# Overlapping the second layer norm and the FFN start with the attention tail: new SBUF and PSUM overlays, split statistics, reordered engine programs

A Trainium2 kernel in raw Bass, reviewed for correctness before it was run.

## The reference

~~~python
import numpy as np
import jax
import jax.numpy as jnp
def _softmax(x, axis=-1):
    return jax.nn.softmax(x, axis=axis)
def _gelu(x):
    return jax.nn.gelu(x, approximate=True)
def _silu(x):
    return jax.nn.silu(x)
def _sigmoid(x):
    return jax.nn.sigmoid(x)
def _layernorm(x, axis=-1, eps=1e-05):
    m = jnp.mean(x, axis=axis, keepdims=True)
    v = jnp.var(x, axis=axis, keepdims=True)
    return (x - m) / jnp.sqrt(v + eps)
def _scatter_add(tgt, idx, src, axis=0):
    return tgt.at[idx].add(src)
def _segment_sum(src, seg, n):
    return jax.ops.segment_sum(src, seg, n)
kernel_name = 'mk_xattn_ffn_d1_seqx_r8_21a750'
def setup_inputs(seed: int=0):
    np.random.seed(seed)
    _w = jnp.asarray
    def _rec_inputs():
        import jax
        import jax.numpy as jnp
        _rk = jax.random.key(seed)
        x = 7.22e-05 + 1 * jax.random.normal(jax.random.fold_in(_rk, 1), (16, 128, 256), jnp.float32)
        _lenS = 128 - jax.random.randint(jax.random.fold_in(_rk, 7), (16,), 0, max(1, 128 // 4) + 1, jnp.int32)
        _lenS2 = 128 - jax.random.randint(jax.random.fold_in(_rk, 8), (16,), 0, max(1, 128 // 4) + 1, jnp.int32)
        _ctx_2048P = jax.random.normal(jax.random.fold_in(_rk, 11), (16, 16, 256), jnp.float32)
        _ctx_2048c = jax.random.dirichlet(jax.random.fold_in(_rk, 511), 0.3 * jnp.ones((16,), jnp.float32), (16, 128))
        _ctx_2048t = jnp.einsum('bsk,bkd->bsd', _ctx_2048c, _ctx_2048P)
        _ctx_2048t = _ctx_2048t * jax.lax.rsqrt(jnp.mean(jnp.square(_ctx_2048t)) + 1e-12) * 0.953939
        ctx_2048 = 4.13588e-05 + 0.999923 * (_ctx_2048t + 0.3 * jax.random.normal(jax.random.fold_in(_rk, 611), (16, 128, 256), jnp.float32))
        return (x, ctx_2048)
    x, ctx_2048 = _rec_inputs()
    def _L0_xattn_setup():
        import jax, jax.numpy as jnp
        import numpy as np
        import math
        EMBED = 256
        HEADS = 32
        GROUPS = 8
        GROUP_HEADS = HEADS // GROUPS
        HEAD_DIM = EMBED // HEADS
        B, S = (4, 128)
        key = jax.random.key(seed)
        ks = jax.random.split(key, 8)
        sc = 0.02
        return {'q': jax.random.normal(ks[0], (B, S, EMBED), jnp.float32), 'k': jax.random.normal(ks[1], (B, S, EMBED), jnp.float32), 'v': jax.random.normal(ks[2], (B, S, EMBED), jnp.float32), 'Wq': jax.random.normal(ks[3], (EMBED, EMBED), jnp.float32) * sc, 'Wk': jax.random.normal(ks[4], (GROUPS * HEAD_DIM, EMBED), jnp.float32) * sc, 'Wv': jax.random.normal(ks[5], (GROUPS * HEAD_DIM, EMBED), jnp.float32) * sc, 'Wfc': jax.random.normal(ks[6], (EMBED, EMBED), jnp.float32) * sc, 'bfc': jnp.zeros((EMBED,), jnp.float32)}
    _L0_xattn_all = _L0_xattn_setup()
    _L0_xattn_in = {k: v for k, v in _L0_xattn_all.items() if k in ('Wq', 'Wk', 'Wv', 'Wfc', 'bfc')}
    del _L0_xattn_all
    def _L0_ffn_setup():
        import jax, jax.numpy as jnp
        import numpy as np
        TOP_K = 4
        key = jax.random.key(seed)
        ks = jax.random.split(key, 8)
        B, S, D, E, H, HS = (2, 256, 256, 16, 128, 512)
        scaled = lambda k, shape, fan: jax.random.normal(k, shape, jnp.float32) * fan ** (-0.5)
        return {'x': jax.random.normal(ks[0], (B, S, D), jnp.float32), 'w_router': scaled(ks[1], (D, E), D), 'we1': scaled(ks[2], (E, D, H), D), 'we3': scaled(ks[3], (E, D, H), D), 'we2': scaled(ks[4], (E, H, D), H), 'ws1': scaled(ks[5], (D, HS), D), 'ws3': scaled(ks[6], (D, HS), D), 'ws2': scaled(ks[7], (HS, D), HS)}
    _L0_ffn_all = _L0_ffn_setup()
    _L0_ffn_in = {k: v for k, v in _L0_ffn_all.items() if k in ('w_router', 'we1', 'we3', 'we2', 'ws1', 'ws3', 'ws2')}
    del _L0_ffn_all
    return {'x': x, 'ctx_2048': ctx_2048, 'L0_xattn_Wq': _L0_xattn_in['Wq'], 'L0_xattn_Wk': _L0_xattn_in['Wk'], 'L0_xattn_Wv': _L0_xattn_in['Wv'], 'L0_xattn_Wfc': _L0_xattn_in['Wfc'], 'L0_xattn_bfc': _L0_xattn_in['bfc'], 'L0_ffn_w_router': _L0_ffn_in['w_router'], 'L0_ffn_we1': _L0_ffn_in['we1'], 'L0_ffn_we3': _L0_ffn_in['we3'], 'L0_ffn_we2': _L0_ffn_in['we2'], 'L0_ffn_ws1': _L0_ffn_in['ws1'], 'L0_ffn_ws3': _L0_ffn_in['ws3'], 'L0_ffn_ws2': _L0_ffn_in['ws2']}
def reference(x, ctx_2048, L0_xattn_Wq, L0_xattn_Wk, L0_xattn_Wv, L0_xattn_Wfc, L0_xattn_bfc, L0_ffn_w_router, L0_ffn_we1, L0_ffn_we3, L0_ffn_we2, L0_ffn_ws1, L0_ffn_ws3, L0_ffn_ws2):
    import jax
    import jax.numpy as jnp
    def _L0_xattn_ref(q, k, v, Wq, Wk, Wv, Wfc, bfc):
        import jax, jax.numpy as jnp
        import numpy as np
        import math
        EMBED = 256
        HEADS = 32
        GROUPS = 8
        GROUP_HEADS = HEADS // GROUPS
        HEAD_DIM = EMBED // HEADS
        B, S = (4, 128)
        N, S_, _ = q.shape
        qh = (q @ Wq.T).reshape(N, S_, HEADS, HEAD_DIM).transpose(0, 2, 1, 3)
        kh = (k @ Wk.T).reshape(N, S_, GROUPS, HEAD_DIM).transpose(0, 2, 1, 3)
        vh = (v @ Wv.T).reshape(N, S_, GROUPS, HEAD_DIM).transpose(0, 2, 1, 3)
        kh = jnp.repeat(kh, GROUP_HEADS, axis=1)
        vh = jnp.repeat(vh, GROUP_HEADS, axis=1)
        score = jnp.einsum('bhqd,bhkd->bhqk', qh, kh) / math.sqrt(HEAD_DIM)
        attn = jax.nn.softmax(score, axis=-1)
        out = jnp.einsum('bhqk,bhkd->bhqd', attn, vh)
        out = out.transpose(0, 2, 1, 3).reshape(N, S_, EMBED)
        return out @ Wfc.T + bfc
    def _L0_ffn_ref(x, w_router, we1, we3, we2, ws1, ws3, ws2):
        import jax, jax.numpy as jnp
        import numpy as np
        TOP_K = 4
        B, S, D = x.shape
        T = B * S
        E = w_router.shape[1]
        xt = x.reshape(T, D)
        probs = jax.nn.softmax(xt @ w_router, axis=-1)
        top_w, top_i = jax.lax.top_k(probs, TOP_K)
        top_w = top_w / jnp.sum(top_w, axis=-1, keepdims=True)
        cw = jnp.zeros((T, E), xt.dtype).at[jnp.arange(T)[:, None], top_i].add(top_w)
        g = jax.nn.silu(jnp.einsum('td,edh->teh', xt, we1)) * jnp.einsum('td,edh->teh', xt, we3)
        g = g * cw[:, :, None]
        moe_out = jnp.einsum('teh,ehd->td', g, we2)
        shared = jax.nn.silu(xt @ ws1) * (xt @ ws3) @ ws2
        k = TOP_K
        out = shared / (k + 1) + moe_out * (k / (k + 1))
        return out.reshape(B, S, D)
    x = x + _L0_xattn_ref(_layernorm(x, axis=-1), ctx_2048, ctx_2048, L0_xattn_Wq, L0_xattn_Wk, L0_xattn_Wv, L0_xattn_Wfc, L0_xattn_bfc)
    x = x + _L0_ffn_ref(_layernorm(x, axis=-1), L0_ffn_w_router, L0_ffn_we1, L0_ffn_we3, L0_ffn_we2, L0_ffn_ws1, L0_ffn_ws3, L0_ffn_ws2)
    return x
_drawn_inputs = setup_inputs
def setup_inputs(seed=0):
    import zlib
    import numpy as np
    out = dict(_drawn_inputs(seed))
    spreads = {'L0_xattn_bfc': (0.0, 0.1)}
    factors = {'L0_xattn_Wq': 8.0, 'L0_xattn_Wk': 8.0}
    for name, (base, spread) in spreads.items():
        noise = np.random.default_rng([zlib.crc32(name.encode()), seed]).standard_normal(out[name].shape)
        drawn = base * np.exp(spread * noise) if base else spread * noise
        out[name] = jnp.asarray(drawn.astype(out[name].dtype))
    for name, factor in factors.items():
        out[name] = (out[name] * factor).astype(out[name].dtype)
    return out
~~~

## The kernel before

This version passed the check below.

Parts that the change does not touch are left out, as marked.

~~~python
import concourse.bass as bass
from concourse import mybir
from contextlib import ExitStack
P = 128
D = 256
KC = D // P
NB = 16
S = 128
T = NB * S
HD = 8
GROUPS, GH = 8, 4
HEADS = GROUPS * GH
QUADS = 4
HALVES = GROUPS // QUADS
PARTS = 3
GROUP_ROWS = QUADS * HD
ROWS = PARTS * GROUP_ROWS
SCALE = 1.0 / HD ** 0.5
EPS = 1e-5
CH = 512
NC = T // CH
CT = CH // P
E = 16
TOP = 4
SHARED = 4
UNITS = SHARED + E
WU = 3 * D
EARLY = 6
QCOLS = HALVES * GH * S
STACKS = 4
PAIRS = GROUPS // 2
PR = PAIRS
QR = 2
VW = 32
GR = 3
SR = 4
LATE = 3
def build(nc, x, ctxT, WqT, WkT, WvT, WfcT, bfc, wr, W, out):
    f32, f32r, f16, bf16 = mybir.dt.float32, mybir.dt.float32r, mybir.dt.float16, mybir.dt.bfloat16
    ALU, ACT, AX = mybir.AluOpType, mybir.ActivationFunctionType, mybir.AxisListType.X
    q_dram = nc.dram_tensor("q_scratch", [ROWS, HALVES * GH, T], f32, kind="Internal").ap()
    cw_dram = nc.dram_tensor("share_scratch", [E, T], f32, kind="Internal").ap()
    x_t = x.rearrange("(b p) d -> p b d", p=P)
    out_t = out.rearrange("(b p) d -> p b d", p=P)
    ctx_t = ctxT.rearrange("(k p) t -> p k t", p=P)
    def weight_view(w):
        return w.rearrange("(k p) n -> p k n", p=P)
    with ExitStack() as ctx:
        def sb(name, shape, dt, where=ctx):
            return where.enter_context(nc.sbuf_tensor(name, shape, dt))
        def sem(name):
            return ctx.enter_context(nc.semaphore(name))
# ... lines 53 to 55 left out
        mv = sb("mv", [P, NB, 2], f32)
        rstd = sb("rstd", [P, NB], f32)
        var = sb("var", [P, NB], f32)
        root = sb("root", [P, NB], f32)
        warm = sb("warm", [P, 1], f32)
        shift = sb("shift", [P, NB], f32)
        newton = sb("newton", [P, NB], f32)
        wr_raw = sb("wr_raw", [P, KC, E], f32)
        wr_cut = sb("wr_cut", [P, KC, 2, E], f32r)
        pair = sb("pair", [2 * E, E], f32)
        raw = [sb(f"raw{i}", [P, WU], f32) for i in range(2)]
        Wu = [sb(f"W{u}", [P, 2, WU], f32r) for u in range(EARLY)]
        att = ExitStack()
        with att:
            wq = sb("wq", [P, KC, D], f32, att)
            wk = sb("wk", [P, KC, HALVES * ROWS], f32, att)
            wv = sb("wv", [P, KC, GROUPS * HD], f32, att)
            wfc = sb("wfc", [P, KC, D], f32, att)
            bias = sb("bias", [P, D], f32, att)
            cT = sb("cT", [P, KC, T], f32, att)
            xn = sb("xn", [P, CT, D], f32, att)
            xT = sb("xT", [P, KC, CH], f32, att)
            qhl = [sb(f"qhl{c}", [P, HALVES, 2, CH], f32r, att) for c in range(QR)]
            kst = sb("kst", [P, HALVES, T], f32r, att)
            minus_hi = sb("minus_hi", [P, 1], f32, att)
            in_part = sb("in_part", [P, PARTS, QUADS], f32, att)
            own = sb("own", [P, QUADS], f32, att)
            vres = sb("vres", [P, CT, GROUPS, HD], f32, att)
            V3 = sb("V3", [P, NB, GROUPS, VW], bf16, att)
            qs = [sb(f"qs{i}", [P, QCOLS], f32r, att) for i in range(STACKS)]
            ks = [sb(f"ks{i}", [P, QUADS, HALVES, S], f32r, att) for i in range(STACKS)]
            p32 = [sb(f"p32_{i}", [P, 2 * GH * S], f32, att) for i in range(PR)]
            phi = [sb(f"phi_{i}", [P, 2 * GH * S], f16, att) for i in range(PR)]
            plo = [sb(f"plo_{i}", [P, 2 * GH * S], f16, att) for i in range(PR)]
            mx = [sb(f"mx{i}", [P, QUADS, HALVES, GH], f32, att) for i in range(STACKS)]
            mrow = [sb(f"mrow{i}", [HEADS, P], f32r, att) for i in range(STACKS)]
            rden = sb("rden", [P, HEADS // 2], f32, att)
            osum = sb("osum", [P, HEADS // 2, HD], f32, att)
            O = sb("O", [P, D], f32, att)
            OT = sb("OT", [P, KC, P], f32, att)
        ex = ExitStack()
        with ex:
            Wu += [sb(f"W{u}", [P, 2, WU], f32r, ex) for u in range(EARLY, UNITS - LATE)]
            x2hi = sb("x2hi", [P, KC, T], f32r, ex)
            x2lo = sb("x2lo", [P, KC, T], f32r, ex)
            cwT = sb("cwT", [E, T], f32, ex)
            shares = [sb(f"shares{i}", [P, CH], f32, ex) for i in range(SR)]
            h = [sb(f"h{i}", [P, CH], f32, ex) for i in range(2)]
            ghi = [sb(f"ghi{i}", [P, CH], f32r, ex) for i in range(GR)]
            glo = [sb(f"glo{i}", [P, CH], f32r, ex) for i in range(GR)]
            router = ExitStack()
            with router:
                xn2 = [sb(f"xn2_{i}", [P, CT, D], f32, router) for i in range(2)]
                lg = sb("lg", [P, NB, E], f32, router)
                pr = sb("pr", [P, NB, E], f32, router)
                above = sb("above", [P, NB, E], f32, router)
                tie = sb("tie", [P, NB, E], f32, router)
                rank = [sb("rank", [P, NB, E], f32, router), lg]
                top8 = sb("top8", [P, NB, 8], f32, router)
                cw = sb("cw", [P, NB, E], f32, router)
                one = sb("one", [P, NB, 1], f32, router)
            Wu += [sb(f"W{u}", [P, 2, WU], f32r, ex) for u in range(UNITS - LATE, UNITS)]
        logitsT = [xn2[c // 2][0:2 * E, 2 * (c % 2):2 * (c % 2) + 2, :].rearrange("p t d -> p (t d)") for c in range(NC)]
        ysb = [raw[m][:, 0:CH] for m in range(KC)]
        def banks(shapes):
            with ExitStack() as here:
                return [here.enter_context(nc.psum_tensor(name, shape, f32)) for name, shape in shapes]
        psQ0, psQ1, psT, psK, psV = banks([("psQ0", [P, CH]), ("psQ1", [P, CH]), ("psT", [P, KC, CH]),
                                           ("psK", [ROWS, CH]), ("psV", [P, 2 * CT, GROUPS * HD])])
        psQ = [psQ0, psQ1]
        psST0, psST1, psO, psM, psS0, psS1 = banks([
            ("psST0", [P, 2 * GH * S]), ("psST1", [P, 2 * GH * S]), ("psO", [P, HEADS // 2, VW]), ("psM", [P, 2 * D]),
            ("psS0", [P, GH * S]), ("psS1", [P, GH * S])])
        psS, psST = [psS0, psS1], [psST0, psST1]
        psH0, psH1, psG0, psG1, psC0, psC1, psY0, psY1 = banks([
            (name, [P, CH]) for name in ("psH0", "psH1", "psG0", "psG1", "psC0", "psC1", "psY0", "psY1")])
        psH, psG, psC, psY = [psH0, psH1], [psG0, psG1], [psC0, psC1], [psY0, psY1]
        x2_banks = [psC, psY]
        x_in = [sem(f"x_in{c}") for c in range(NC)]
        ctx_in = [sem(f"ctx_in{c}") for c in range(NC)]
        wq_in, wk_in, wv_in, wfc_in, bias_in, wr_in = (sem(n) for n in (
            "wq_in", "wk_in", "wv_in", "wfc_in", "bias_in", "wr_in"))
        raw_in = [sem(f"raw_in{i}") for i in range(2)]
        ident_zero, ident_made, fill_made = sem("ident_zero"), sem("ident_made"), sem("fill_made")
        ks_zero, ks_ready, ks_made = sem("ks_zero"), sem("ks_ready"), sem("ks_made")
        ks_other_made, own_made = sem("ks_other_made"), sem("own_made")
        part_ones, part_made = sem("part_ones"), sem("part_made")
        dve_steps = sem("dve_steps")
        warm_made, var_made, root_made = sem("warm_made"), sem("var_made"), sem("root_made")
        rstd_made = sem("rstd_made")
        xn_made, xT_psum, xT_made = sem("xn_made"), sem("xT_psum"), sem("xT_made")
        k_psum, v_psum, q_psum = sem("k_psum"), sem("v_psum"), sem("q_psum")
# ... lines 148 to 179 left out
        def batches(eng, body, peeled=1):
            for b in range(peeled):
                body(b, b % STACKS, b // STACKS)
            with eng.Fori(0, (NB - STACKS) // STACKS) as i:
                for u in range(peeled, STACKS + peeled):
                    body(STACKS * i + u, u % STACKS, i + u // STACKS)
            for b in range(NB - STACKS + peeled, NB):
                body(b, b % STACKS, b // STACKS)
        CUTS = ((0, 1), (2, 3), (4, 5), ())
        Q_PART, K_PART = (0, 1, 0), (0, 0, 1)
        def first(b):
            return known(b) and b == 0
        def last(b):
            return known(b) and b == NB - 1
        def slot_after(slot, turn, by):
            return (slot + by) % STACKS, turn + (slot + by) // STACKS
        def exists(b):
            return not known(b) or 0 <= b < NB
        STACKED = 16 * PARTS * HALVES
        def g_slot_used(n, u):
            return n - (GR - 1) if u >= GR else n - (UNITS % GR) + 1 if u < UNITS % GR else n - (UNITS % GR) - GR + 1
        block = ctx.enter_context(nc.Block())
        @block.sync
        def _(sp):
            for c in range(NC):
                cs, bs = slice(c * CH, (c + 1) * CH), slice(c * CT, (c + 1) * CT)
                sp.dma_start(cT[:, :, cs], ctx_t[:, :, cs]).then_inc(ctx_in[c], 16)
                sp.dma_start(xres[:, bs, :], x_t[:, bs, :]).then_inc(x_in[c], 16)
            sp.dma_start(bias[:], bfc.partition_broadcast(P)).then_inc(bias_in, 16)
            sp.dma_start(wfc[:], weight_view(WfcT)).then_inc(wfc_in, 16)
            sp.dma_start(wr_raw[:], weight_view(wr)).then_inc(wr_in, 16)
            def load_stack(b, slot):
                sp.dma_start(qs[slot][0:ROWS, :].bitcast(f32).rearrange("p (g t) -> p g t", t=S),
                             q_dram.rearrange("p g (b t) -> p g b t", t=S)[:, :, bass.ds(b, 1), :]
                             .rearrange("p g b t -> p g (b t)")).then_inc(stack_in[slot], 16)
            def store(c, part):
                for half in range(HALVES):
                    sp.dma_start(q_dram[part * GROUP_ROWS:(part + 1) * GROUP_ROWS, half * GH:(half + 1) * GH,
                                        c * CH:(c + 1) * CH].rearrange("r j t -> j r t"),
                                 qhl[c % QR][:, half, Q_PART[part], :].bitcast(f32)).then_inc(stacked[c], 16)
            def load_row(b, slot):
                sp.wait_ge(row_made, b + 1)
                sp.dma_start(qs[slot][ROWS:ROWS + QUADS, :].bitcast(f32), mrow[slot][:].bitcast(f32))\
                  .then_inc(row_in[slot], 16)
            for c in range(NC):
                if c == NC - 1:
                    sp.wait_ge(fill_made, STACKS)
                    load_row(0, 0)
                sp.wait_ge(q_hi_made, HALVES * (c + 1))
                for part in (0, 2):
                    store(c, part)
                sp.wait_ge(q_lo_made, HALVES * (c + 1))
                store(c, 1)
                if c == 0:
                    sp.wait_ge(stacked[0], STACKED)
                    for b in range(STACKS):
                        load_stack(b, b)
            def sp_batch(b, slot, turn):
                if not first(b):
                    load_row(b, slot)
                if first(b):
                    for c in range(1, NC):
                        sp.wait_ge(stacked[c], STACKED)
                elif exists(b + STACKS - 1):
                    sp.wait_ge(st_psum, PAIRS * b)
                    load_stack(b + STACKS - 1, (slot + STACKS - 1) % STACKS)
            batches(sp, sp_batch)
            def store_out(c):
                bs = bass.ds(c * CT, CT)
                sp.wait_ge(final, 2 * (c + 1))
                sp.dma_start(out_t[:, bs, :], xres[:, bs, :]).then_inc(stored, 16)
            def load_shares(c, es):
                for e in es:
                    wait(sp, prod_done, UNITS * c + SHARED + e + 1 - (SR if e >= SR else SR + SHARED))
                    sp.dma_start(shares[e % SR][:], cw_dram[e, :][bass.ds(c * CH, CH)].partition_broadcast(P))\
                      .then_inc(share_in[e % SR], 16)
            for c in range(NC):
                cs = slice(c * CH, (c + 1) * CH)
                sp.wait_ge(cwT_made, c + 1)
                sp.dma_start(cw_dram[:, cs], cwT[:, cs]).then_inc(cw_stored[c], 16)
                if c == 0:
                    sp.wait_ge(cw_stored[0], 16)
                    load_shares(0, range(SR))
            load_shares(0, range(SR, E))
            for c in range(1, NC):
                sp.wait_ge(cw_stored[c], 16)
            with sp.Fori(1, NC) as c:
                load_shares(c, range(SR))
                store_out(c - 1)
                load_shares(c, range(SR, E))
            store_out(NC - 1)
            sp.wait_ge(stored, 16 * NC)
        @block.scalar
        def _(act):
            act.dma_start(wk[:], weight_view(WkT)).then_inc(wk_in, 16)
            act.dma_start(wv[:], weight_view(WvT)).then_inc(wv_in, 16)
            act.dma_start(wq[:], weight_view(WqT)).then_inc(wq_in, 16)
            def roots(c, bs):
                act.wait_ge(var_made, c + 1)
                act.activation(root[:, bs], var[:, bs], ACT.Sqrt).then_inc(root_made, 1)
            act.wait_ge(warm_made, 1)
            act.activation(warm[:], warm[:], ACT.Sqrt)
            def high_k(c, half):
                act.wait_ge(k_psum, HALVES * c + half + 1)
                act.activation(kst[0:ROWS, half, c * CH:(c + 1) * CH], psK[:], ACT.Copy).then_inc(k_hi_made, 1)
            def norm_x(c):
                act.wait_ge(rstd_made, c + 1)
                wait(act, xT_psum, c)
                for t in range(CT):
                    b = c * CT + t
                    act.activation(xn[:, t, :], xres[:, b, :], ACT.Identity, bias=shift[:, b:b + 1],
                                   scale=rstd[:, b:b + 1]).then_inc(xn_made, 1)
            def high_w(u):
                act.wait_ge(raw_in[u % 2], 16 * (u // 2 + 1))
                act.activation(Wu[u][:, 0, :], raw[u % 2][:], ACT.Copy).then_inc(w_hi, 1)
            def block_keys(b, slot):
                for quad in range(QUADS - 1, QUADS):
# ... lines 297 to 300 left out
            for c in range(NC):
# ... lines 302 to 305 left out
                wait(act, q_psum, 2 * c)
                act.activation(xT[:], psT[:], ACT.Copy).then_inc(xT_made, 1)
                if c + 1 < NC:
                    roots(c + 1, slice((c + 1) * CT, (c + 2) * CT))
# ... lines 310 to 312 left out
                for half in range(HALVES):
                    act.wait_ge(q_psum, 2 * c + half + 1)
                    if half == 0 and c >= QR:
                        act.wait_ge(stacked[c - QR], STACKED)
                    act.activation(qhl[c % QR][:, half, 0, :], psQ[half][:], ACT.Copy).then_inc(q_hi_made, 1)
                for u in CUTS[c]:
                    high_w(u)
                if c == 0:
                    act.wait_ge(own_made, 1)
                    act.wait_ge(k_lo_made, HALVES)
                if c < 2:
                    block_keys(c, c)
            act.wait_ge(k_lo_made, HALVES * NC)
            def act_oT(b):
                act.wait_ge(oT_psum, b + 1)
                act.activation(OT[:].rearrange("p k t -> p (k t)"), psM[:, 0:D], ACT.Copy).then_inc(oT_made, 1)
            def act_batch(b, slot, turn):
                for p in range(PAIRS):
                    n, r = PAIRS * b + p, p
                    if p == 1 and exists(b + 2):
                        block_keys(b + 2, (slot + 2) % STACKS)
                    act.wait_ge(st_psum, n + 1)
                    wait(act, pv_done, n - PR + 1)
                    act.activation(phi[r][:], psST[p % 2][:], ACT.Exp, scale=SCALE).then_inc(phi_made, 1)
                    wait(act, plo_made, n - PR + 1)
                    act.activation(p32[r][:], psST[p % 2][:], ACT.Exp, scale=SCALE).then_inc(p32_made, 1)
                    if p == 3 and exists(b - 1):
                        act_oT(b - 1)
            batches(act, act_batch, peeled=2)
            act_oT(NB - 1)
            roots(NC, slice(0, NB))
            def high_x2(c):
                act.wait_ge(x2_psum, c + 1)
                for k in range(KC):
                    act.activation(x2hi[:, k, c * CH:(c + 1) * CH], x2_banks[c % 2][k][:], ACT.Copy)\
                       .then_inc(x2_hi_made, 1)
            def silu(n, u):
                act.wait_ge(up_done, n + 1)
                wait(act, glo_made, n - 1)
                act.activation(h[u % 2][:], psH[u % 2][:], ACT.Silu).then_inc(silu_done, 1)
            def high_g(n, u):
                act.wait_ge(prod_done, n + 1)
                wait(act, down_done, g_slot_used(n, u))
                act.activation(ghi[u % GR][:], h[u % 2][:], ACT.Copy).then_inc(ghi_made, 1)
            high_x2(0)
            high_x2(1)
            silu(0, 0)
            high_x2(2)
            high_g(0, 0)
            high_x2(3)
            silu(1, 1)
            high_g(1, 1)
            for c in range(NC):
                act.wait_ge(logitsT_psum, c + 1)
                act.activation(logitsT[c], psC[c % 2][0:2 * E, :], ACT.Copy)\
                   .then_inc(logitsT_made, 1)
            act.wait_ge(shifted, 1)
            act.activation(pr[:], lg[:], ACT.Exp).then_inc(exps, 1)
            for u in range(2, SHARED):
                silu(u, u)
                high_g(u, u)
            for c in range(NC):
                act.wait_ge(cwT_psum, c + 1)
                act.activation(cwT[:, c * CH:(c + 1) * CH], psC[c % 2][0:E, :], ACT.Copy).then_inc(cwT_made, 1)
            def act_y(c):
                act.wait_ge(down_done, UNITS * (c + 1))
                for m in range(KC):
                    act.activation(ysb[m], psY[m][:], ACT.Copy).then_inc(y_made, 1)
            def act_chunk(c):
                for u in range(SHARED if first(c) else 0, UNITS):
                    silu(UNITS * c + u, u)
                    high_g(UNITS * c + u, u)
                    if u == 1:
                        act_y(c - 1)
# ... lines 387 to 391 left out
        def _(pool):
# ... lines 393 to 415 left out
            for slot in range(STACKS):
# ... lines 417 to 421 left out
                pool.affine_select(out=rows, in_=rows.bitcast(f32), compare_op=ALU.not_equal, fill=-1.0, base=0,
                                   pattern=[[-1, QUADS], [0, HALVES * S]], channel_multiplier=1).then_inc(ks_ready, 1)
                pool.wait_ge(ks_ready, slot + 1)
            pool.wait_ge(bias_in, 16)
# ... lines 426 to 438 left out
            batches(pool, pool_batch)
            pool.wait_ge(x1_made, NB)
            for u in range(EARLY, UNITS):
                cut_lo(u)
        @block.vector
        def _(dve):
            steps = Steps(dve, dve_steps)
            def variances(bs):
                for b in range(bs.start, bs.stop):
                    ins = dve.bn_aggr(mv[:, b, :], stats[:, b, :])
                steps.link(ins)
                dve.tensor_scalar(var[:, bs], mv[:, bs, 1], EPS, None, ALU.add).then_inc(var_made, 1)
            def make_rstd(times, bs):
                dve.wait_ge(root_made, times)
                steps.link(dve.reciprocal(rstd[:, bs], root[:, bs]))
# ... lines 454 to 457 left out
                dve.scalar_tensor_tensor(shift[:, bs], mv[:, bs, 0], -1.0, rstd[:, bs], ALU.mult, ALU.mult)\
                   .then_inc(rstd_made, 1)
            def cut_hi(u):
                dve.wait_ge(raw_in[u % 2], 16 * (u // 2 + 1))
                dve.tensor_copy(Wu[u][:, 0, :], raw[u % 2][:]).then_inc(w_hi, 1)
            def normed(to, b):
                return dve.tensor_scalar(to, xres[:, b, :], mv[:, b, 0:1], rstd[:, b:b + 1], ALU.subtract, ALU.mult)
# ... lines 465 to 488 left out
            def keys_lo(c, half):
                here = kst[0:ROWS, half, c * CH:(c + 1) * CH]
                dve.wait_ge(k_hi_made, HALVES * c + half + 1)
                dve.scalar_tensor_tensor(here, here.bitcast(f32), minus_hi[0:ROWS, :], psK[:], ALU.mult, ALU.add)\
                   .then_inc(k_lo_made, 1)
# ... lines 494 to 516 left out
            for c in range(NC):
# ... lines 518 to 527 left out
                for half in range(HALVES):
                    dve.wait_ge(q_hi_made, HALVES * c + half + 1)
                    if half == 0 and c >= QR:
                        dve.wait_ge(stacked[c - QR], STACKED)
                    dve.tensor_tensor(qhl[c % QR][:, half, 1, :], psQ[half][:], qhl[c % QR][:, half, 0, :].bitcast(f32),
                                      ALU.subtract).then_inc(q_lo_made, 1)
# ... lines 534 to 537 left out
                if c == 0:
                    dve.wait_ge(k_lo_made, HALVES)
                if c < 2:
                    block_keys(c, c)
            def combine(b, half):
                dve.wait_ge(pv_done, PAIRS * b + 2 * half + 2)
                wait(dve, half_made, 2 * b + half)
# ... lines 545 to 553 left out
            def x1_tile(b):
                return xres[:, bass.ds(b, 1), :].rearrange("p b d -> p (b d)")
            def residual(b):
                dve.wait_ge(fc_done, b + 1)
                dve.tensor_tensor(x1_tile(b), psM[:, D:2 * D], x1_tile(b), ALU.add).then_inc(x1_made, 1)
            def x1_stats(b):
                dve.wait_ge(x1_made, b + 1)
                dve.bn_stats(stats[:, bass.ds(b, 1), :].rearrange("p b s -> p (b s)"), x1_tile(b))
            def dve_batch(b, slot, turn):
# ... lines 563 to 577 left out
                if exists(b - 2):
                    residual(b - 2)
                if exists(b - 1):
                    combine(b - 1, 1)
                if exists(b + 2):
                    for g in (0, 1):
                        maximum(b + 2, g, two_on)
                if exists(b + 2):
                    maximum(b + 2, 2, two_on)
                if exists(b - 2):
                    x1_stats(b - 2)
            for g in range(3):
                maximum(1, g, 1)
            dve.wait_ge(bias_added, NC)
            batches(dve, dve_batch, peeled=2)
            combine(NB - 1, 0)
            residual(NB - 2)
            combine(NB - 1, 1)
            residual(NB - 1)
            x1_stats(NB - 2)
            x1_stats(NB - 1)
            steps.link(dve.tensor_copy(newton[:], rstd[:]))
            def products(c, u):
                hu, n = h[u % 2][:], UNITS * c + u
                dve.wait_ge(silu_done, n + 1)
                dve.wait_ge(gate_done, n + 1)
                if u < SHARED:
                    dve.scalar_tensor_tensor(hu, hu, 1.0 / (TOP + 1), psG[u % 2][:], ALU.mult, ALU.mult)\
                       .then_inc(prod_done, 1)
                else:
                    steps.link(dve.tensor_tensor(hu, hu, psG[u % 2][:], ALU.mult))
                    e = u - SHARED
                    dve.wait_ge(share_in[e % SR], 16 * (E // SR * c + e // SR + 1))
                    dve.tensor_tensor(hu, hu, shares[e % SR][:], ALU.mult).then_inc(prod_done, 1)
            def low_g(n, u):
                dve.wait_ge(ghi_made, n + 1)
                wait(dve, down_done, g_slot_used(n, u))
                dve.tensor_tensor(glo[u % GR][:], h[u % 2][:], ghi[u % GR][:].bitcast(f32), ALU.subtract)\
                   .then_inc(glo_made, 1)
            def norm_x2(c):
                wait(dve, x2_psum, c - 1)
                for t in range(CT):
                    normed(xn2[c % 2][:, t, :], c * CT + t).then_inc(xn_made, 1)
            def low_x2(c):
                for k in range(KC):
                    dve.wait_ge(x2_hi_made, KC * c + k + 1)
                    here = slice(c * CH, (c + 1) * CH)
                    dve.tensor_tensor(x2lo[:, k, here], x2_banks[c % 2][k][:], x2hi[:, k, here].bitcast(f32),
                                      ALU.subtract).then_inc(x2_lo_made, 1)
            variances(slice(0, NB))
            make_rstd(NC + 1, slice(0, NB))
            dve.wait_ge(rstd_made, NC + 1)
            norm_x2(0)
            norm_x2(1)
            dve.wait_ge(wr_in, 16)
            steps.link(dve.tensor_copy(wr_cut[:, :, 0, :], wr_raw[:]))
            dve.tensor_tensor(wr_cut[:, :, 1, :], wr_raw[:], wr_cut[:, :, 0, :].bitcast(f32), ALU.subtract)
            dve.tensor_tensor(pair[:], ident[0:2 * E, 0:E], ident[0:2 * E, E:2 * E], ALU.add).then_inc(wr_made, 1)
            low_x2(0)
            norm_x2(2)
            low_x2(1)
            norm_x2(3)
            products(0, 0)
            low_x2(2)
            low_g(0, 0)
            low_x2(3)
            products(0, 1)
            cut_hi(EARLY)
            low_g(1, 1)
            cut_hi(EARLY + 1)
            dve.wait_ge(logits, 1)
            lps = psC[0][:, 0:NB * E].rearrange("p (b e) -> p b e", e=E)
            per_expert = [P, NB, E]
            steps.link(dve.tensor_reduce(one[:, :, 0], lps, AX, ALU.max))
# ... lines 652 to 654 left out
            steps.link(dve.reciprocal(one[:], one[:]))
            steps.link(dve.tensor_tensor(pr[:], pr[:], one[:].broadcast_to(per_expert), ALU.mult))
            for b in range(NB):
                ins = dve.max(top8[:, b, :], pr[:, b, :])
# ... lines 659 to 678 left out
            steps.link(dve.tensor_scalar(one[:], one[:], TOP / (TOP + 1.0), None, ALU.mult))
            dve.tensor_tensor(cw[:], lg[:], one[:].broadcast_to(per_expert), ALU.mult).then_inc(cw_made, 1)
            def add_y(c):
                dve.wait_ge(yT_psum, c + 1)
                for i in range(2):
                    here = xres[:, bass.ds(c * CT + 2 * i, 2), :].rearrange("p b d -> p (b d)")
                    dve.tensor_tensor(here, psC[i][:], here, ALU.add).then_inc(final, 1)
            for u in range(3, UNITS):
                products(0, u)
# ... lines 688 to 702 left out
        def _(pe):
# ... lines 704 to 717 left out
            def keys(c, half):
                wait(pe, k_lo_made, HALVES * c + half)
                for k in range(KC):
                    ins = mm(psK[:], wk[:, k, half * ROWS:(half + 1) * ROWS], cT[:, k, c * CH:(c + 1) * CH],
# ... lines 722 to 727 left out
            def queries(c, half):
                wait(pe, q_lo_made, HALVES * (c - 1) + half + 1)
                for k in range(KC):
                    ins = mm(psQ[half][:], wq[:, k, half * P:(half + 1) * P], xT[:, k, :],
# ... lines 732 to 773 left out
            def scores_T(b, p, slot, turn):
# ... lines 775 to 782 left out
                ins.then_inc(st_psum, 1)
            def values(b, p):
                r = p
                if p % 2 == 0:
# ... lines 787 to 796 left out
            def transpose_O(b):
# ... lines 798 to 801 left out
                ins.then_inc(oT_psum, 1)
            def project(b):
                pe.wait_ge(oT_made, b + 1)
                for k in range(KC):
                    ins = mm(psM[:, D:2 * D], OT[:, k, :], wfc[:, k, :], start=k == 0, stop=k == KC - 1)
                ins.then_inc(fc_done, 1)
            def pe_batch(b, slot, turn):
# ... lines 809 to 826 left out
                if exists(b - 1):
                    values(b - 1, 3)
                if exists(b + 2):
                    scores(b + 2, 0, *two_on)
# ... lines 831 to 834 left out
                scores_T(b, 3, slot, turn)
                values(b, 0)
                if exists(b - 1):
                    transpose_O(b - 1)
                if exists(b + 2):
                    scores(b + 2, 2, *two_on)
            for g in range(3):
                scores(1, g, 1, 0)
            pe.wait_ge(xT_made, NC)
            pe.wait_ge(k_lo_made, HALVES * NC)
            pe.wait_ge(q_lo_made, HALVES * NC)
            pe.wait_ge(wfc_in, 16)
            batches(pe, pe_batch, peeled=2)
            project(NB - 2)
            for p in (1, 2, 3):
                values(NB - 1, p)
            transpose_O(NB - 1)
            project(NB - 1)
            def transpose_x2(c):
                wait(pe, x2_lo_made, KC * (c - 1))
                for t in range(CT):
                    pe.wait_ge(xn_made, NB + c * CT + t + 1)
                    for k in range(KC):
                        ins = pe.transpose(x2_banks[c % 2][k][:, t * P:(t + 1) * P],
                                           xn2[c % 2][:, t, k * P:(k + 1) * P], ident[:])
                ins.then_inc(x2_psum, 1)
            def router_logits():
                pe.wait_ge(wr_made, 1)
                pe.wait_ge(x2_lo_made, KC * NC)
                for c in range(NC):
                    wait(pe, logitsT_made, c - 1)
                    i = 0
                    for k in range(KC):
                        for xs in (x2hi, x2lo):
                            ins = mm(psC[c % 2][0:2 * E, :], wr_cut[:, k, :, :].rearrange("p a e -> p (a e)"), xs[:, k, c * CH:(c + 1) * CH],
                                     start=i == 0, stop=i == 2 * KC - 1)
                            i += 1
                    ins.then_inc(logitsT_psum, 1)
                pe.wait_ge(logitsT_made, NC)
                for b in range(NB):
                    ins = mm(psC[0][:, b * E:(b + 1) * E], logitsT[b // CT][:, (b % CT) * P:(b % CT + 1) * P], pair[:],
                             start=True, stop=True)
                ins.then_inc(logits, 1)
            def cut_products(to, w, col, c):
                i = 0
                for k in range(KC):
                    at = w[:, 0, col + k * P:col + (k + 1) * P], w[:, 1, col + k * P:col + (k + 1) * P]
                    for ws, xv in ((at[0], x2hi), (at[1], x2hi), (at[0], x2lo)):
                        ins = mm(to, ws, xv[:, k, bass.ds(c * CH, CH)], start=i == 0, stop=i == 3 * KC - 1)
                        i += 1
                return ins
            def up(c, u):
                n = UNITS * c + u
                pe.wait_ge(w_lo, u + 1)
                wait(pe, silu_done, n - 1)
                cut_products(psH[u % 2][:], Wu[u], 0, c).then_inc(up_done, 1)
                wait(pe, prod_done, n - 1)
                cut_products(psG[u % 2][:], Wu[u], D, c).then_inc(gate_done, 1)
            def down(c, u):
                if u == 0:
                    wait(pe, y_made, KC * c)
                pe.wait_ge(glo_made, UNITS * c + u + 1)
                for m in range(KC):
                    at = 2 * D + m * P
# ... lines 899 to 904 left out
            def transpose_y(c):
                pe.wait_ge(y_made, KC * (c + 1))
                pe.wait_ge(prod_done, UNITS * (c + 1))
                for t in range(CT):
                    for m in range(KC):
                        ins = pe.transpose(psC[t // 2][:, ((t % 2) * KC + m) * P:((t % 2) * KC + m + 1) * P],
                                           ysb[m][:, t * P:(t + 1) * P], ident[:])
                ins.then_inc(yT_psum, 1)
            def pe_chunk(c, start=0):
                for u in range(start, UNITS):
                    up(c, u)
                    if u < 2:
                        down(c - 1, UNITS - 2 + u)
                    else:
                        if u == 2 and not first(c):
                            transpose_y(c - 1)
                        down(c, u - 2)
                    if u == SHARED and first(c):
                        weights_T()
            def weights_T():
                pe.wait_ge(cw_made, 1)
                for c in range(NC):
                    wait(pe, cwT_made, c - 1)
                    for t in range(CT):
                        ins = pe.transpose(psC[c % 2][0:E, t * P:(t + 1) * P], cw[:, c * CT + t, :], ident[:])
                    ins.then_inc(cwT_psum, 1)
            transpose_x2(0)
            transpose_x2(1)
            pe.wait_ge(x2_lo_made, KC)
            up(0, 0)
            transpose_x2(2)
            transpose_x2(3)
            up(0, 1)
            router_logits()
            pe_chunk(0, 2)
            with pe.Fori(1, NC) as c:
                pe_chunk(c)
            down(NC - 1, UNITS - 2)
            down(NC - 1, UNITS - 1)
            transpose_y(NC - 1)
def kernel(x, ctx_2048, L0_xattn_Wq, L0_xattn_Wk, L0_xattn_Wv, L0_xattn_Wfc, L0_xattn_bfc, L0_ffn_w_router,
           L0_ffn_we1, L0_ffn_we3, L0_ffn_we2, L0_ffn_ws1, L0_ffn_ws3, L0_ffn_ws2):
# ... lines 947 to 968 left out
    for name, v in arrays.items():
        v = np.ascontiguousarray(v)
        given[f"in_{name}"] = v
        args[name] = nc.dram_tensor(f"in_{name}", v.shape, mybir.dt.from_np(v.dtype), kind="ExternalInput").ap()
    out = nc.dram_tensor("out_0", (T, D), mybir.dt.float32, kind="ExternalOutput").ap()
# ... lines 974 to 977 left out
~~~

## The change

The change starts the second layer norm before the last attention batch has finished. Statistics for the first twelve row tiles (`SOON`) and the last four (`REST`) are made separately, and the x2 transposes are interleaved with the last projection and the first up-products. The SBUF order is rearranged so that `x2hi`, `x2lo` and `shares` lie over attention buffers that are already dead, and `xn2` and `logitsT` become views of `shares`. The x2 transposes and router logits swap PSUM banks, so chunk 0 can be transposed while `psO` and `psM` still serve attention, and each router chunk waits only for its own x2 chunk.

~~~diff
--- before.py
+++ after.py
@@ -33,9 +33,9 @@
 QR = 2
 VW = 32
 GR = 3
 SR = 4
-LATE = 3
+LATE = 2
 def build(nc, x, ctxT, WqT, WkT, WvT, WfcT, bfc, wr, W, out):
     f32, f32r, f16, bf16 = mybir.dt.float32, mybir.dt.float32r, mybir.dt.float16, mybir.dt.bfloat16
     ALU, ACT, AX = mybir.AluOpType, mybir.ActivationFunctionType, mybir.AxisListType.X
     q_dram = nc.dram_tensor("q_scratch", [ROWS, HALVES * GH, T], f32, kind="Internal").ap()
@@ -66,17 +66,17 @@
         raw = [sb(f"raw{i}", [P, WU], f32) for i in range(2)]
         Wu = [sb(f"W{u}", [P, 2, WU], f32r) for u in range(EARLY)]
         att = ExitStack()
         with att:
+            cT = sb("cT", [P, KC, T], f32, att)
+            qhl = [sb(f"qhl{c}", [P, HALVES, 2, CH], f32r, att) for c in range(QR)]
+            xn = sb("xn", [P, CT, D], f32, att)
+            xT = sb("xT", [P, KC, CH], f32, att)
             wq = sb("wq", [P, KC, D], f32, att)
             wk = sb("wk", [P, KC, HALVES * ROWS], f32, att)
             wv = sb("wv", [P, KC, GROUPS * HD], f32, att)
             wfc = sb("wfc", [P, KC, D], f32, att)
             bias = sb("bias", [P, D], f32, att)
-            cT = sb("cT", [P, KC, T], f32, att)
-            xn = sb("xn", [P, CT, D], f32, att)
-            xT = sb("xT", [P, KC, CH], f32, att)
-            qhl = [sb(f"qhl{c}", [P, HALVES, 2, CH], f32r, att) for c in range(QR)]
             kst = sb("kst", [P, HALVES, T], f32r, att)
             minus_hi = sb("minus_hi", [P, 1], f32, att)
             in_part = sb("in_part", [P, PARTS, QUADS], f32, att)
             own = sb("own", [P, QUADS], f32, att)
@@ -94,19 +94,18 @@
             O = sb("O", [P, D], f32, att)
             OT = sb("OT", [P, KC, P], f32, att)
         ex = ExitStack()
         with ex:
-            Wu += [sb(f"W{u}", [P, 2, WU], f32r, ex) for u in range(EARLY, UNITS - LATE)]
             x2hi = sb("x2hi", [P, KC, T], f32r, ex)
             x2lo = sb("x2lo", [P, KC, T], f32r, ex)
+            shares = sb("shares", [P, SR, CH], f32, ex)
+            Wu += [sb(f"W{u}", [P, 2, WU], f32r, ex) for u in range(EARLY, UNITS - LATE)]
             cwT = sb("cwT", [E, T], f32, ex)
-            shares = [sb(f"shares{i}", [P, CH], f32, ex) for i in range(SR)]
             h = [sb(f"h{i}", [P, CH], f32, ex) for i in range(2)]
             ghi = [sb(f"ghi{i}", [P, CH], f32r, ex) for i in range(GR)]
             glo = [sb(f"glo{i}", [P, CH], f32r, ex) for i in range(GR)]
             router = ExitStack()
             with router:
-                xn2 = [sb(f"xn2_{i}", [P, CT, D], f32, router) for i in range(2)]
                 lg = sb("lg", [P, NB, E], f32, router)
                 pr = sb("pr", [P, NB, E], f32, router)
                 above = sb("above", [P, NB, E], f32, router)
                 tie = sb("tie", [P, NB, E], f32, router)
@@ -114,9 +113,10 @@
                 top8 = sb("top8", [P, NB, 8], f32, router)
                 cw = sb("cw", [P, NB, E], f32, router)
                 one = sb("one", [P, NB, 1], f32, router)
             Wu += [sb(f"W{u}", [P, 2, WU], f32r, ex) for u in range(UNITS - LATE, UNITS)]
-        logitsT = [xn2[c // 2][0:2 * E, 2 * (c % 2):2 * (c % 2) + 2, :].rearrange("p t d -> p (t d)") for c in range(NC)]
+        xn2 = [shares[:, 2 * i:2 * i + 2, :].rearrange("p a (t d) -> p (a t) d", d=D) for i in range(2)]
+        logitsT = [shares[0:2 * E, c, :] for c in range(NC)]
         ysb = [raw[m][:, 0:CH] for m in range(KC)]
         def banks(shapes):
             with ExitStack() as here:
                 return [here.enter_context(nc.psum_tensor(name, shape, f32)) for name, shape in shapes]
@@ -129,9 +129,9 @@
         psS, psST = [psS0, psS1], [psST0, psST1]
         psH0, psH1, psG0, psG1, psC0, psC1, psY0, psY1 = banks([
             (name, [P, CH]) for name in ("psH0", "psH1", "psG0", "psG1", "psC0", "psC1", "psY0", "psY1")])
         psH, psG, psC, psY = [psH0, psH1], [psG0, psG1], [psC0, psC1], [psY0, psY1]
-        x2_banks = [psC, psY]
+        x2_banks = [psY, psC]
         x_in = [sem(f"x_in{c}") for c in range(NC)]
         ctx_in = [sem(f"ctx_in{c}") for c in range(NC)]
         wq_in, wk_in, wv_in, wfc_in, bias_in, wr_in = (sem(n) for n in (
             "wq_in", "wk_in", "wv_in", "wfc_in", "bias_in", "wr_in"))
@@ -185,8 +185,9 @@
                     body(STACKS * i + u, u % STACKS, i + u // STACKS)
             for b in range(NB - STACKS + peeled, NB):
                 body(b, b % STACKS, b // STACKS)
         CUTS = ((0, 1), (2, 3), (4, 5), ())
+        SOON, REST = slice(0, (NC - 1) * CT), slice((NC - 1) * CT, NB)
         Q_PART, K_PART = (0, 1, 0), (0, 0, 1)
         def first(b):
             return known(b) and b == 0
         def last(b):
@@ -250,9 +251,9 @@
                 sp.dma_start(out_t[:, bs, :], xres[:, bs, :]).then_inc(stored, 16)
             def load_shares(c, es):
                 for e in es:
                     wait(sp, prod_done, UNITS * c + SHARED + e + 1 - (SR if e >= SR else SR + SHARED))
-                    sp.dma_start(shares[e % SR][:], cw_dram[e, :][bass.ds(c * CH, CH)].partition_broadcast(P))\
+                    sp.dma_start(shares[:, e % SR, :], cw_dram[e, :][bass.ds(c * CH, CH)].partition_broadcast(P))\
                       .then_inc(share_in[e % SR], 16)
             for c in range(NC):
                 cs = slice(c * CH, (c + 1) * CH)
                 sp.wait_ge(cwT_made, c + 1)
@@ -338,10 +339,8 @@
                     act.activation(p32[r][:], psST[p % 2][:], ACT.Exp, scale=SCALE).then_inc(p32_made, 1)
                     if p == 3 and exists(b - 1):
                         act_oT(b - 1)
             batches(act, act_batch, peeled=2)
-            act_oT(NB - 1)
-            roots(NC, slice(0, NB))
             def high_x2(c):
                 act.wait_ge(x2_psum, c + 1)
                 for k in range(KC):
                     act.activation(x2hi[:, k, c * CH:(c + 1) * CH], x2_banks[c % 2][k][:], ACT.Copy)\
@@ -353,20 +352,22 @@
             def high_g(n, u):
                 act.wait_ge(prod_done, n + 1)
                 wait(act, down_done, g_slot_used(n, u))
                 act.activation(ghi[u % GR][:], h[u % 2][:], ACT.Copy).then_inc(ghi_made, 1)
+            roots(NC, SOON)
             high_x2(0)
+            act_oT(NB - 1)
             high_x2(1)
+            roots(NC + 1, REST)
+            high_x2(2)
             silu(0, 0)
-            high_x2(2)
             high_g(0, 0)
             high_x2(3)
             silu(1, 1)
             high_g(1, 1)
             for c in range(NC):
                 act.wait_ge(logitsT_psum, c + 1)
-                act.activation(logitsT[c], psC[c % 2][0:2 * E, :], ACT.Copy)\
-                   .then_inc(logitsT_made, 1)
+                act.activation(logitsT[c], psY[c % 2][0:2 * E, :], ACT.Copy).then_inc(logitsT_made, 1)
             act.wait_ge(shifted, 1)
             act.activation(pr[:], lg[:], ACT.Exp).then_inc(exps, 1)
             for u in range(2, SHARED):
                 silu(u, u)
@@ -589,15 +590,8 @@
             for g in range(3):
                 maximum(1, g, 1)
             dve.wait_ge(bias_added, NC)
             batches(dve, dve_batch, peeled=2)
-            combine(NB - 1, 0)
-            residual(NB - 2)
-            combine(NB - 1, 1)
-            residual(NB - 1)
-            x1_stats(NB - 2)
-            x1_stats(NB - 1)
-            steps.link(dve.tensor_copy(newton[:], rstd[:]))
             def products(c, u):
                 hu, n = h[u % 2][:], UNITS * c + u
                 dve.wait_ge(silu_done, n + 1)
                 dve.wait_ge(gate_done, n + 1)
@@ -607,9 +601,9 @@
                 else:
                     steps.link(dve.tensor_tensor(hu, hu, psG[u % 2][:], ALU.mult))
                     e = u - SHARED
                     dve.wait_ge(share_in[e % SR], 16 * (E // SR * c + e // SR + 1))
-                    dve.tensor_tensor(hu, hu, shares[e % SR][:], ALU.mult).then_inc(prod_done, 1)
+                    dve.tensor_tensor(hu, hu, shares[:, e % SR, :], ALU.mult).then_inc(prod_done, 1)
             def low_g(n, u):
                 dve.wait_ge(ghi_made, n + 1)
                 wait(dve, down_done, g_slot_used(n, u))
                 dve.tensor_tensor(glo[u % GR][:], h[u % 2][:], ghi[u % GR][:].bitcast(f32), ALU.subtract)\
@@ -623,23 +617,32 @@
                     dve.wait_ge(x2_hi_made, KC * c + k + 1)
                     here = slice(c * CH, (c + 1) * CH)
                     dve.tensor_tensor(x2lo[:, k, here], x2_banks[c % 2][k][:], x2hi[:, k, here].bitcast(f32),
                                       ALU.subtract).then_inc(x2_lo_made, 1)
-            variances(slice(0, NB))
-            make_rstd(NC + 1, slice(0, NB))
-            dve.wait_ge(rstd_made, NC + 1)
-            norm_x2(0)
-            norm_x2(1)
+            variances(SOON)
+            combine(NB - 1, 0)
+            residual(NB - 2)
+            make_rstd(NC + 1, SOON)
             dve.wait_ge(wr_in, 16)
             steps.link(dve.tensor_copy(wr_cut[:, :, 0, :], wr_raw[:]))
             dve.tensor_tensor(wr_cut[:, :, 1, :], wr_raw[:], wr_cut[:, :, 0, :].bitcast(f32), ALU.subtract)
             dve.tensor_tensor(pair[:], ident[0:2 * E, 0:E], ident[0:2 * E, E:2 * E], ALU.add).then_inc(wr_made, 1)
+            norm_x2(0)
+            combine(NB - 1, 1)
+            norm_x2(1)
             low_x2(0)
+            residual(NB - 1)
+            x1_stats(NB - 2)
+            x1_stats(NB - 1)
+            steps.link(dve.tensor_copy(newton[:], rstd[:]))
+            variances(REST)
             norm_x2(2)
             low_x2(1)
+            make_rstd(NC + 2, REST)
+            dve.wait_ge(rstd_made, NC + 2)
             norm_x2(3)
+            low_x2(2)
             products(0, 0)
-            low_x2(2)
             low_g(0, 0)
             low_x2(3)
             products(0, 1)
             cut_hi(EARLY)
@@ -845,29 +848,28 @@
             pe.wait_ge(q_lo_made, HALVES * NC)
             pe.wait_ge(wfc_in, 16)
             batches(pe, pe_batch, peeled=2)
             project(NB - 2)
-            for p in (1, 2, 3):
-                values(NB - 1, p)
-            transpose_O(NB - 1)
-            project(NB - 1)
             def transpose_x2(c):
                 wait(pe, x2_lo_made, KC * (c - 1))
+                if c == 1:
+                    pe.wait_ge(x1_made, NB)
                 for t in range(CT):
                     pe.wait_ge(xn_made, NB + c * CT + t + 1)
                     for k in range(KC):
                         ins = pe.transpose(x2_banks[c % 2][k][:, t * P:(t + 1) * P],
                                            xn2[c % 2][:, t, k * P:(k + 1) * P], ident[:])
                 ins.then_inc(x2_psum, 1)
             def router_logits():
                 pe.wait_ge(wr_made, 1)
-                pe.wait_ge(x2_lo_made, KC * NC)
                 for c in range(NC):
+                    pe.wait_ge(x2_lo_made, KC * (c + 1))
                     wait(pe, logitsT_made, c - 1)
                     i = 0
                     for k in range(KC):
                         for xs in (x2hi, x2lo):
-                            ins = mm(psC[c % 2][0:2 * E, :], wr_cut[:, k, :, :].rearrange("p a e -> p (a e)"), xs[:, k, c * CH:(c + 1) * CH],
+                            ins = mm(psY[c % 2][0:2 * E, :], wr_cut[:, k, :, :].rearrange("p a e -> p (a e)"),
+                                     xs[:, k, c * CH:(c + 1) * CH],
                                      start=i == 0, stop=i == 2 * KC - 1)
                             i += 1
                     ins.then_inc(logitsT_psum, 1)
                 pe.wait_ge(logitsT_made, NC)
@@ -927,15 +929,20 @@
                     wait(pe, cwT_made, c - 1)
                     for t in range(CT):
                         ins = pe.transpose(psC[c % 2][0:E, t * P:(t + 1) * P], cw[:, c * CT + t, :], ident[:])
                     ins.then_inc(cwT_psum, 1)
+            values(NB - 1, 1)
+            values(NB - 1, 2)
+            values(NB - 1, 3)
             transpose_x2(0)
-            transpose_x2(1)
+            transpose_O(NB - 1)
+            project(NB - 1)
             pe.wait_ge(x2_lo_made, KC)
             up(0, 0)
+            transpose_x2(1)
             transpose_x2(2)
+            up(0, 1)
             transpose_x2(3)
-            up(0, 1)
             router_logits()
             pe_chunk(0, 2)
             with pe.Fori(1, NC) as c:
                 pe_chunk(c)
~~~

## The check

The check is the build for the chip, then a run in the instruction-level simulator with its race detector on. The run must end, and the outputs must be finite and agree with the reference within bounds. The ways it can end:

A. it passes
B. a data race: two accesses to the same memory (SBUF, PSUM or DRAM) that nothing orders, a PSUM bank conflict among them
C. a semaphore race: a wait that different increments can meet, or an increment or clear that is not ordered with a wait and can change what the wait sees
D. deadlock or hang: instructions wait on each other for ever, whether the build finds the cycle, the simulator stops, or the run times out
E. NaN or inf turns up in an output or on the way
F. wrong values: finite, but they differ from the reference by more than the check allows
G. a read of memory that was never written or still holds another tile's data, or an access out of bounds
H. the build refuses the kernel: no space, an operand or instruction that the hardware rules do not allow, or a check of the builder such as low-precision accumulation
I. the chip stops the program with an error

## The review, before the run

**SBUF overlays.** In bytes per partition, `cT` and `x2hi` both take 0–16384. `qhl` and `x2lo` both take 16384–32768. `xn` plus `xT` and `shares` both take 32768–40960. The old tenants' last readers are PE matmuls and the `stacked` stores, and both are ordered through `stack_in`, `q_psum` and `q_hi_made` before the tail. W6 starts at 40960 over `wq`…`wfc`; it is written only after `x1_made` reaches NB. `h` lies over `p32` and `phi`; `silu(0, 0)` waits `up_done`, which follows `values(NB - 1, 3)`. The `ex` total is unchanged, since `LATE` only moves one unit. Safe.

**`xn2`, `logitsT` and `shares` as one buffer.** `norm_x2(2)` waits `x2_psum` ≥ 1 and `norm_x2(3)` waits ≥ 2. `logitsT` is written after `logitsT_psum`, behind all x2 transposes on PE. The share DMAs follow `logits`, `cw_made`, `cwT_made` and `cw_stored[0]`. The `rearrange` gives [P, 4, 256], as before. Safe.

**Statistics.** `variances(SOON)` reads stats 0–11; later `x1_stats` waits on `x1_made` have already covered those writes. The `newton` link covers stats 14 and 15. `var_made`, `root_made` and `rstd_made` reach NC+1 and NC+2, matching their waits. `norm_x2(0)` loses its explicit `rstd_made` wait, but the `wr_cut` link stands in for it. Safe.

**Deadlock.** ACT runs `roots(NC, SOON)`, `high_x2(0)`, `act_oT(15)`, `high_x2(1)`, `roots(NC + 1, REST)`, `high_x2(2)`. DVE and PE supply each of these in a compatible order. `project(15)` follows `residual(14)` through `combine(15, 1)`. No cycle found.

**PSUM, early banks.** `psY` is banks 6 and 7, the old `psS`. Chunk 0 writes there after `xn_made`, behind the last maxima on DVE. `psC` is banks 4 and 5, the old `psO` and `psM`. Chunk 1 waits `x1_made` ≥ NB, which covers `combine(15, 1)`, `act_oT(15)` and `residual(15)`. Safe.

**PSUM, router logits: the least trustworthy place.** With `x2_banks = [psY, psC]`, chunk 2 is transposed into `psY[0]` and `psY[1]`. Its readers are `high_x2(2)` on ACT and `low_x2(2)` on DVE. `router_logits` now writes `psY[c % 2][0:2 * E, :]` after `pe.wait_ge(x2_lo_made, KC * (c + 1))`.

- At c=0 the wait is 2, but releasing `psY[0]` from chunk 2 needs `x2_lo_made` ≥ 5.
- At c=1 the wait is 4, but releasing `psY[1]` needs ≥ 6.
- The old wait, `KC * NC` = 8, covered every reader.

Nothing earlier on PE closes the gap:

- `transpose_x2(3)` waits `x2_lo_made` ≥ 4, which is chunk 1.
- It also waits `xn_made` up to NB+16, from `norm_x2(3)`. DVE runs `norm_x2(3)` and only then `low_x2(2)`, so that increment precedes the read.
- `up(0, 1)` asks for `silu_done` and `prod_done` ≥ 0, which orders nothing.
- `wr_made` is early, and `logitsT_made` at c=0 and c=1 asks for nothing.
- On ACT, `roots(NC + 1, REST)` precedes `high_x2(2)`, so its chain does not cover that read either.

The timing is also close. After the fourth tile of `norm_x2(3)`, PE has two transposes left and then writes `psY[0]`. DVE goes straight into a 512-column read of the same bank. Partitions 0–31 are common to both accesses. The Trainium skill's PSUM page calls a TensorE write against a VectorE access in one bank and quadrant a collision, with wrong data for the reader. If the matmul lands first, `x2lo` for chunk 2 would hold finite garbage on those partitions, but the missing order should be reported first.

From c=2 on the waits (6 and 8) are sufficient. `psC[0]` for the final logits is covered by the 8.

Chances: A 7%, B 85%, C 1%, D 2%, E 1%, F 2%, G 1%, H 1%, I 0%.

Forecast: B.

## The result

The version failed with a data race.

~~~text
PsumBankConflict: PSUM bank conflict (core 0): PE WRITE(psY0) and the earlier DVE READ(psY0) both use PSUM bank 6, partitions 0-31, and nothing orders them: the earlier instruction is DVE instruction #476 and engine PE is only synchronized with DVE instructions through #475. Two engines may not access one 2048-byte PSUM bank within the same 32-partition quadrant at the same time, reads included and whether or not their bytes overlap (here partitions 0-127 on DVE and 0-31 on PE): the bank is one single-ported RAM per partition and the hardware does not arbitrate. On trn2 the NEFF runs to completion and NRT reports TRAINIUM_NC_ERROR_TYPE_PSUM_COLLISION (NRT_EXEC_COMPLETED_WITH_ERR, code 1004), a colliding read can return corrupted data and a colliding Activation or DVE write is mostly dropped; measured for every pairing of a PE write, an Activation read or write and a DVE read or write in one block, clean across quadrants and across banks. Order the two with a semaphore wait, or put them on different banks. (neuron-cc's scheduler fences such pairs, in a pass concourse does not run; Tile serializes the accesses to each PSUM bank.)
Prior Instruction I-2177 : DVE TensorTensor wait:S[x2_hi_made]>=5 out=[dt.float32r@x2lo_set+1024:[[4096, 128], [1, 512]]] in=[dt.float32@psY0_set:[[512, 128], [1, 512]], dt.float32@x2hi_set+1024:[[4096, 128], [1, 512]]] op=AluOpType.subtract  update:S[x2_lo_made]++1
Current Instruction I-4245 :  PE Matmult wait:S[x2_lo_made]>=2 out=[dt.float32@psY0_set:[[512, 32], [1, 512]]] in=[dt.float32r@x2hi_set:[[4096, 128], [1, 512]], dt.float32r@wr_cut_set:[[64, 128], [1, 32]]] start_tensor_calc=True stop_tensor_calc=False tile_size=(128, 32) tile_position=(0, 0) 
~~~

## The repair

A later version passed the same check. Against the failing version:

~~~diff
--- before.py
+++ after.py
@@ -856,19 +856,19 @@
                 for t in range(CT):
                     pe.wait_ge(xn_made, NB + c * CT + t + 1)
                     for k in range(KC):
                         ins = pe.transpose(x2_banks[c % 2][k][:, t * P:(t + 1) * P],
                                            xn2[c % 2][:, t, k * P:(k + 1) * P], ident[:])
                 ins.then_inc(x2_psum, 1)
             def router_logits():
                 pe.wait_ge(wr_made, 1)
                 for c in range(NC):
-                    pe.wait_ge(x2_lo_made, KC * (c + 1))
+                    pe.wait_ge(x2_lo_made, KC * max(c + 1, NC - 1))
                     wait(pe, logitsT_made, c - 1)
                     i = 0
                     for k in range(KC):
                         for xs in (x2hi, x2lo):
                             ins = mm(psY[c % 2][0:2 * E, :], wr_cut[:, k, :, :].rearrange("p a e -> p (a e)"),
                                      xs[:, k, c * CH:(c + 1) * CH],
                                      start=i == 0, stop=i == 2 * KC - 1)
                             i += 1
                     ins.then_inc(logitsT_psum, 1)
~~~

## Why

The fault lies in one changed wait, taken together with the banks it guards. `x2_banks = [psY, psC]` and the index `x2_banks[c % 2][k]` put chunk 2 into `psY[0]` (k=0) and `psY[1]` (k=1). `router_logits` writes its partial results into `psY[c % 2][0:2 * E, :]`. Before the change it first waited `pe.wait_ge(x2_lo_made, KC * NC)`, which is 8, so every reader of every x2 chunk had finished. The change moved the wait into the loop as `pe.wait_ge(x2_lo_made, KC * (c + 1))`. That count covers the SBUF inputs of trip c, `x2hi` and `x2lo` of chunk c. At c=0 and c=1 it does not cover the readers that still hold the output bank.

`x2_lo_made` rises by one per `tensor_tensor` in `low_x2`, twice per chunk. The read of `psY[0]` in `low_x2(2)` at k=0 gives the fifth increment, and the read of `psY[1]` at k=1 gives the sixth. Trip c=0 waits for 2 and trip c=1 for 4.

The message matches trip c=0. The earlier instruction waits `x2_hi_made` ≥ 5, which is `KC * c + k + 1` at c=2, k=0. It writes `x2lo_set+1024`, the columns of chunk 2. The later one waits `x2_lo_made` ≥ 2, reads `wr_cut_set`, writes 32 partitions of `psY0_set` and has `start_tensor_calc=True`. That is the first matmul of the first router trip.

The nearest order PE has comes through `transpose_x2(3)`, which waits `xn_made` up to NB+16. DVE's code order is `norm_x2(3)`, then `low_x2(2)`, so that increment comes just before the read. This fits "only synchronized with DVE instructions through #475" against the read at #476, although the message does not say what #475 is. `up(0, 1)` stands between the transposes on PE. Its waits on `silu_done` and `prod_done` are for 0, so they add nothing.

The repair changes one line: `KC * max(c + 1, NC - 1)`. The waits become 6, 6, 6 and 8. With 6, both instructions of `low_x2(2)` have completed, so DVE has left both `psY` banks. It also releases ACT: `low_x2(2)` waits `x2_hi_made` ≥ 5 and ≥ 6, the two increments of `high_x2(2)`. So the repair adds a real order on the last readers' completion; it does not merely silence the check. Trip c=3 still waits for 8, which covers `low_x2(3)` before `psC[0]` is used for the final logits. The wait cannot close a cycle, because DVE has `low_x2(2)` ahead of `products(0, 0)` and needs nothing from the router there; the later version passed.

The repaired version keeps the SBUF reordering, `LATE = 2`, the `shares` views, the `SOON`/`REST` split, the bank swap and the new order of work on the engines. None of them has to be undone. The bank swap is not a fault by itself: before the change, chunk 2 and the router also shared a pair of banks (`psC`), and the wait for 8 covered it.

Three things are not settled. The tool reports one pair only. By the printed lines, trip c=1 against `low_x2(2)` at k=1, and trip c=0 against the ACT read in `high_x2(2)`, lacked an order too (not run). Whether the outputs were wrong in the failing run is not shown.

## On a chip

Yes, it can do harm on a chip when the two accesses overlap. The Trainium skill's page "PSUM — Partial Sum Buffer" records a TensorE write against a VectorE read in one bank and quadrant as an error: the run still goes to its end, completes with status 1004, and the colliding reader mostly gets wrong data. By the code, a router matmul that came first would also replace chunk 2's values on partitions 0–31 before `low_x2(2)` reads them; no chip run of this kernel is shown.

## The review in hindsight

The review was right in letter and in place. The deciding step was to read the new wait as a release of the output bank and not only as readiness of the inputs: "At c=0 the wait is 2, but releasing `psY[0]` from chunk 2 needs `x2_lo_made` ≥ 5." It then looked for any other edge that could cover the read and followed `xn_made` to `norm_x2(3)`, one step before the read on DVE. The tool's #475 against #476 agrees with that.

It also listed trip c=1 (4 against 6) and the uncovered ACT read. The tool's single message does not confirm them, but the repair's wait for 6 covers both. Its clearing of the SBUF overlays, the split statistics and the early bank handovers stands, since the passing version keeps all of them.

## What to carry to other kernels

When one wait for everything is split into a wait per trip, recount it for both roles: the data the trip reads and the last readers of the bank it overwrites. If buffers are reused modulo 2, the bank of trip 0 may have been last held by chunk 2, so the count that releases it can be higher than the count that makes the trip's input ready. Readers on different engines each need an edge; where one wait is meant to serve for two readers, check that the awaited reader itself waited for the completion of the other's last read.
